# A change to a kernel

A Trainium2 kernel in raw Bass. Each change is traced through the code before it is run; then its result is given, and at the end why.

## The inputs

From the reference program:

~~~python
kernel_name = 'mk_flamingo_gated_d2_seqx_r4_b92ee8'
~~~

The reference program's inputs, by name, type and shape:

~~~text
x: float32 [16, 112, 1024]
ctx_4096: float32 [16, 375, 1024]
g_xattn: float32 [2]
g_ffn: float32 [2]
L0_xattn_Wq: float32 [1536, 1024]
L0_xattn_Wk: float32 [384, 1024]
L0_xattn_Wv: float32 [384, 1024]
L0_xattn_Wo: float32 [1024, 1536]
L0_ffn_weight_scales: float32 [1024, 64]
L0_ffn_weight_q: int32 [1024, 1024]
L1_xattn_Wq: float32 [1024, 1024]
L1_xattn_bq: float32 [1024]
L1_xattn_Wk: float32 [1024, 1024]
L1_xattn_bk: float32 [1024]
L1_ffn_W: float32 [1024, 1024]
L1_ffn_b: float32 [1024]
L1_ffn_A: float32 [64, 1024]
L1_ffn_B: float32 [1024, 64]
L1_ffn_gate_w: float32 [4, 1024]
L1_ffn_gate_b: float32 [4]
~~~

## The kernel

This version passes the check below. Parts that the changes do not touch are left out, as marked.

~~~python
from contextlib import ExitStack
import concourse.bass as bass
from concourse import mybir
F32 = mybir.dt.float32
F16 = mybir.dt.float16
BF16 = mybir.dt.bfloat16
I32 = mybir.dt.int32
ALU = mybir.AluOpType
ACT = mybir.ActivationFunctionType
AX = mybir.AxisListType
P = 128
B, Q, D = 16, 112, 1024
S = 375
R = B * Q
TILES = R // P
KD = D // P
H, KV, HD = 16, 4, 96
G = H // KV
QW, KW = H * HD, KV * HD
WA = QW + 2 * KW
KO = QW // P
KO_EARLY = 7
# ... lines 23 to 30 stand in the diff
CH = [(0, 128), (128, 128), (256, 119)]
HALF = 512
RING = 4
EPS = 1e-5
WS = 64.0
MS = 16.0
PASSES = ((0, 0), (0, 1), (1, 0))
def wait(eng, sem, value):
    if isinstance(value, int) and value <= 0:
        return
    eng.wait_ge(sem, value)
# ... lines 42 to 49 left out
def inside(t, n):
    return not isinstance(t, int) or 0 <= t < n
def rows(t, size):
    return bass.ds(t * size, size)
# ... lines 54 to 78 left out
def build(nc, x, ctx_nat, ctx_t, gates, wa, wo, q4, sc4, wq1, wk1, bq1, bk1, w1, b1, wag, wb, gate_b, out):
    qk_s = nc.dram_tensor("qk_scratch", [2, HD, H + KV, R], F16).ap()
    v_s = nc.dram_tensor("v_scratch", [R, 2, KW], F16).ap()
    o_s = nc.dram_tensor("o_scratch", [2, QW, R], F16).ap()
# ... lines 83 to 85 left out
    with ExitStack() as whole:
        def alloc(scope):
            def sb(name, shape, dt):
                return scope.enter_context(nc.sbuf_tensor(name, shape, dt))
            def pb(name, shape, dt):
                return scope.enter_context(nc.psum_tensor(name, shape, dt))
# ... lines 92 to 101 left out
        sb, _ = alloc(whole)
        ident32 = sb("ident32", [P, P], F32)
        ident = sb("ident", [P, P], F16)
# ... lines 105 to 109 left out
        with ExitStack() as mid:
            sb, _ = alloc(mid)
# ... lines 112 to 115 left out
            mm = nc.tensor.matmul
            with ExitStack() as ab:
                sb, _ = alloc(ab)
                wkv_p = sb("wkv_p", [P, 2, KD, 2 * KW], F16)
                with ExitStack() as aw:
                    sb, _ = alloc(aw)
# ... lines 122 to 131 left out
                    with ExitStack() as st:
                        sb, pb = alloc(st)
# ... lines 134 to 167 left out
                        def in_raw(n):
                            cols, parts = pieces[n][3:]
                            at = raw[:, n % RING, 0:cols]
# ... lines 171 to 178 left out
                        def _(sp):
                            for n, (src, _, _, cols, _) in enumerate(pieces):
                                wait(sp, w_lo, n - RING + 1)
                                sp.dma_start(raw[:, n % RING, 0:cols], src).then_inc(loaded[n % RING], 16)
# ... lines 183 to 186 left out
                        def _(pool):
# ... lines 188 to 194 left out
                            pool.tensor_copy(ident[:, :], ident32[:, :]).then_inc(ident_cast, 1)
# ... lines 196 to 199 left out
                        def _(act):
                            act.dma_start(gate_in[:, :], gates.to_broadcast([P, 4])).then_inc(small_loaded, 16)
# ... lines 202 to 205 left out
                            def high(n):
                                act.wait_ge(loaded[n % RING], 16 * (n // RING + 1))
                                act.activation(pieces[n][1], in_raw(n), ACT.Copy, scale=WS).then_inc(w_hi, 1)
# ... lines 209 to 226 left out
                        def _(dve):
                            def low(n):
                                _, hi_part, dst = pieces[n][0:3]
# ... lines 230 to 266 left out
                        def _(pe):
# ... lines 268 to 324 left out
                    with ExitStack() as st:
                        sb, pb = alloc(st)
# ... lines 327 to 355 left out
                        def _(sp):
# ... lines 357 to 363 left out
                            def slot(j, p, t):
# ... lines 365 to 368 left out
                                if inside(t + 2, TILES):
                                    sp.wait_ge(ytr_done, t + 1)
                                    sp.dma_start(xin[:, p, :], x[rows(t + 2, P), :]).then_inc(x_loaded[p], 16)
                                sp.wait_ge(lo, NC * (t + 1))
                                sp.dma_start(v_s[rows(t, P), :, :], val[:, p, :, :]).then_inc(v_stored[p], 16)
                            run_slots(sp, slot, TILES)
                        @block.gpsimd
                        def _(pool):
# ... lines 377 to 384 left out
                        def _(act):
                            def yT_high(p, t):
                                act.wait_ge(ytr_done, t + 1)
                                act.activation(yT[:, p, 0, :, :], tr.rearrange("p h (k r) -> p (h k) r", r=P),
                                               ACT.Copy).then_inc(yT_hi, 1)
                            yT_high(0, 0)
                            def chunk(j, p, t, c):
                                act.wait_ge(proj, NC * t + c + 1)
                                if c < HC:
                                    wait(act, htr, HC * t + c - 1)
                                    dst = nat[:, (p + c) % 2, 0, :]
                                else:
                                    wait(act, v_stored[p], 16 * j)
                                    dst = val[:, p, 0, :]
                                scale = (1.0 if c >= QW // KW else HD ** -0.5) / WS
                                act.activation(dst, pr[:, c % 3, 0:KW], ACT.Copy, scale=scale).then_inc(hi, 1)
                            def head_read(j, p, t, c):
                                if (p + c) % 2 == 0:
# ... lines 403 to 405 left out
                                    act.activation(heads[:, p, :, G * c:G * (c + 1), :],
                                                   ht[0:HD, 0, :].rearrange("d (l g r) -> d l g r", l=2, g=G),
                                                   ACT.Copy).then_inc(ht_read[0], 1)
                            def store_heads(j, p, t):
# ... lines 410 to 412 left out
                                for part in range(2):
                                    act.dma_start(qk_s[part, :, :, rows(t, P)], heads[:, p, part, :, :]).then_inc(qk_stored[p], 16)
                            def store_w4(j, p, t):
                                for n, k, h in pieces_of(j, p, t):
                                    act.wait_ge(codes_free, n + 1)
                                    act.dma_start(w4_s[:, rows(n, HALF)], w4_out[:, h, :]).then_inc(w4_stored[h], 16)
# ... lines 419 to 435 left out
                        def _(dve):
# ... lines 437 to 445 left out
                            def chunk(j, p, t, c):
# ... lines 447 to 449 left out
                                dve.scalar_tensor_tensor(out=both[:, 1, :], in0=pr[:, c % 3, 0:KW], scalar=scale,
                                                         in1=both[:, 0, :], op0=ALU.mult, op1=ALU.subtract).then_inc(lo, 1)
# ... lines 452 to 462 left out
                            def dequantize(n, k, h, part):
# ... lines 464 to 479 left out
                                if part == 5:
                                    wait(dve, w4_stored[h], 16 * k)
                                    dve.tensor_tensor(w4_out[:, h, :], mag[:, :], scale4[:, :], ALU.mult).then_inc(codes_free, 1)
# ... lines 483 to 499 left out
                        def _(pe):
# ... lines 501 to 506 left out
                            def project(j, p, t, c):
                                wait(pe, lo, NC * t + c - 2)
                                for n, (a, b) in enumerate(PASSES):
                                    for k in range(KD):
                                        last = mm(pr[:, c % 3, 0:KW], yT[:, p, a, k, :], weight(b, k, c),
                                                  start=(n == 0 and k == 0), stop=(n == 2 and k == KD - 1))
                                last.then_inc(proj, 1)
                            def head_transposes(j, p, t, c):
# ... lines 515 to 518 left out
                                for part in range(2):
                                    for g in range(G):
                                        at = slice((part * G + g) * P, (part * G + g + 1) * P)
                                        if c < QW // KW:
                                            last = pe.transpose(ht[0:HD, bank, at], nat[:, bank, part, g * HD:(g + 1) * HD], ident[:, :])
                                        elif g < G - 1:
                                            last = pe.transpose(ht[0:HD, bank, at], nat[:, bank, part, g * P:g * P + HD], ident[:, :])
                                        else:
                                            for i in range(G - 1):
                                                last = pe.transpose(ht[32 * i:32 * i + 32, bank, at],
                                                                    nat[:, bank, part, i * P + HD:(i + 1) * P], ident[:, :])
# ... lines 530 to 540 left out
                            run_slots(pe, slot, TILES)
                    retire_semaphores()
                wo_early = mid.enter_context(nc.sbuf_tensor("wo_early", [P, 2, KO_EARLY, D], F16, side="right"))
                with ExitStack() as st:
# ... lines 545 to 565 stand in the diff
                    kv_done, kv_hi, kv_lo = sem("b_kv_done"), sem("b_kv_hi"), sem("b_kv_lo")
                    top_scored, topped = sem("b_top_scored"), sem("b_topped")
                    turned, turn_free = sem("b_turned"), sem("b_turn_free")
                    row_loaded = [sem(f"b_row_loaded{i}") for i in range(2)]
                    scored, exped, p_lo = sem("b_scored"), sem("b_exped"), sem("b_p_lo")
                    pv, summed, o_read = sem("b_pv"), sem("b_summed"), sem("b_o_read")
                    o_hi, o_lo = sem("b_o_hi"), sem("b_o_lo")
                    o_stored = [sem(f"b_o_stored{i}") for i in range(2)]
                    wo_loaded, wo_hi, wo_lo = sem("b_wo_loaded"), sem("b_wo_hi"), sem("b_wo_lo")
                    def wo_chunk(b, i, odd):
                        if not isinstance(b, int) or b < B - 2:
                            return None
                        n, r = divmod(STEPS * (b - (B - 2)) + i, 2)
                        return n if r == odd and n < KO_EARLY else None
                    KEYS = [(Q + a, n) for a, n in CH] + [(0, Q)]
                    BLOCK = 3 * KD
                    READ_AT = (2, 4, 6, 9, 12, 15)
                    TOP_AT = 7
                    def projected_in(i):
# ... lines 585 to 599 stand in the diff
                        def load_qk(j, p, b):
                            wait(sp, exped, 2 * STEPS * (b - 1))
                            for part in range(2):
                                sp.dma_start(qT[0:HD, p, part, :, :], qk_s[part, :, 0:H, rows(b, Q)]).then_inc(qk_loaded[p], 16)
# ... lines 604 to 610 stand in the diff
                        def load_row(p, b, half):
                            sp.wait_ge(turn_free, rows_turn(b, half) + 1)
# ... lines 613 to 622 stand in the diff
                            sp.wait_ge(qk_stored[i], 32 * (TILES // 2))
                            sp.wait_ge(w4_stored[i], 16 * KD)
                        for n in range(2):
                            load_qk(0, n, n)
                            load_v(0, n, n)
                        load_row(0, 0, 0)
                        load_row(0, 0, 1)
                        def slot(j, p, b):
                            if inside(b - 1, B):
                                load_row(p, b, 1)
                                if inside(b + 1, B):
                                    load_qk(j, 1 - p, b + 1)
# ... lines 635 to 651 stand in the diff
                    def _(pool):
                        def split_piece(p, b, k):
                            if k == 0:
                                wait(pool, kv_done, 6 * (b - 1))
                            split_low(pool, p, b, k)
                        def prob_low(b, i):
                            n = STEPS * b + i
# ... lines 659 to 665 stand in the diff
                            pool.tensor_tensor(oo[:, g % 2, 1, :], o32[:, g % 2, :], oo[:, g % 2, 0, :],
                                               ALU.subtract).then_inc(o_lo, 1)
# ... lines 668 to 678 stand in the diff
                                    prob_low(b + 1, 0)
# ... lines 680 to 687 stand in the diff
                            if k == 0:
                                wait(act, kv_done, 6 * (b - 1))
                            split_high(act, p, b, k)
                        def block_high(p, b, k):
                            act.wait_ge(kv_done, 6 * b + k + 1)
                            if k < 3:
                                act.activation(kT[0:HD, p, 0, k, Q:SA], kv_ps[0:HD, k % 2, 0:S], ACT.Copy,
                                               scale=1.0 / WS).then_inc(kv_hi, 1)
                                act.activation(kT[32 * k:32 * k + 32, p, 0, 3, Q:SA], kv_ps[HD:P, k % 2, 0:S], ACT.Copy,
                                               scale=1.0 / WS).then_inc(kv_hi, 1)
                            else:
                                n = CH[k - 3][1]
                                act.activation(vv[0:n, p, k - 3, 0, :, 0:HD],
                                               kv_ps[0:n, k % 2, 0:KW].rearrange("s (g d) -> s g d", g=KV), ACT.Copy,
                                               scale=1.0 / WS).then_inc(kv_hi, 1)
# ... lines 703 to 709 stand in the diff
                            m = KEYS[c][1]
# ... lines 711 to 721 stand in the diff
                        row_read(0, 0)
                        block_high(0, 0, 5)
                        row_read(0, 1)
                        exponent(0, 0)
                        def wo_load(n):
                            wait(act, wo_lo, n)
                            act.dma_start(wo_in[:, :], wo[:, n, :]).then_inc(wo_loaded, 16)
                        def wo_high(n):
                            act.wait_ge(wo_loaded, 16 * (n + 1))
                            act.activation(wo_early[:, 0, n, :], wo_in[:, :], ACT.Copy, scale=WS).then_inc(wo_hi, 1)
                        def slot(j, p, b):
                            for i in range(STEPS):
                                if i == 0 and inside(b - 1, B):
                                    row_read(b, 1)
                                if i == 12 and inside(b + 1, B):
                                    row_read(b + 1, 0)
                                if i in READ_AT and inside(b + 1, B):
                                    block_high(1 - p, b + 1, READ_AT.index(i))
                                if i < STEPS - 1:
# ... lines 741 to 751 stand in the diff
                                    wo_load(wo_chunk(b, i, 0))
# ... lines 753 to 760 stand in the diff
                            dve.wait_ge(kv_hi, kv_count(b, k))
                            if k < 3:
                                dve.scalar_tensor_tensor(out=kT[0:HD, p, 1, k, Q:SA], in0=kv_ps[0:HD, k % 2, 0:S], scalar=1.0 / WS,
                                                         in1=kT[0:HD, p, 0, k, Q:SA], op0=ALU.mult, op1=ALU.subtract).then_inc(kv_lo, 1)
                                part = slice(32 * k, 32 * k + 32)
                                dve.scalar_tensor_tensor(out=kT[part, p, 1, 3, Q:SA], in0=kv_ps[HD:P, k % 2, 0:S], scalar=1.0 / WS,
                                                         in1=kT[part, p, 0, 3, Q:SA], op0=ALU.mult, op1=ALU.subtract).then_inc(kv_lo, 1)
                            else:
                                n = CH[k - 3][1]
                                dve.scalar_tensor_tensor(out=vv[0:n, p, k - 3, 1, :, 0:HD],
                                                         in0=kv_ps[0:n, k % 2, 0:KW].rearrange("s (g d) -> s g d", g=KV),
                                                         scalar=1.0 / WS, in1=vv[0:n, p, k - 3, 0, :, 0:HD],
                                                         op0=ALU.mult, op1=ALU.subtract).then_inc(kv_lo, 1)
                        def top(b, t):
                            dve.wait_ge(top_scored, H // 2 * b + t + 1)
                            dve.tensor_reduce(nmax[:, 2 * t:2 * t + 2], mx_ps[0:Q, :, 0:SA], AX.X, ALU.max,
# ... lines 777 to 800 stand in the diff
                        for t in range(4):
                            top(0, t)
                        block_low(0, 0, 4)
                        for t in range(4, 8):
                            top(0, t)
                        block_low(0, 0, 5)
                        def slot(j, p, b):
# ... lines 808 to 831 stand in the diff
                            k, r = divmod(m, BLOCK)
                            i, d = divmod(r, KD)
                            u, w = PASSES[i]
                            if m == 0:
                                pe.wait_ge(split_lo, KD * (b + 1))
                            if r == 0:
                                wait(pe, kv_lo, kv_count(b, k - 2) if k >= 2 else kv_count(b - 1, k + 4))
                            if k < 3:
                                last = mm(kv_ps[:, k % 2, 0:S], wkv_p[:, w, d, k * P:(k + 1) * P], cT[:, p, u, d, 0:S],
                                          start=(r == 0), stop=(r == BLOCK - 1))
                            else:
                                a, n = CH[k - 3]
                                last = mm(kv_ps[0:n, k % 2, 0:KW], cT[:, p, u, d, a:a + n], wkv_p[:, w, d, KW:2 * KW],
# ... lines 845 to 847 left out
                        def top_scores(j, p, b, t):
                            if t == 0:
                                pe.wait_ge(kv_hi, kv_count(b, 2))
                                pe.wait_ge(qk_loaded[p], 64 * (j + 1))
                            wait(pe, topped, H // 2 * b + t)
                            for i in range(2):
                                h = 2 * t + i
                                last = mm(mx_ps[0:Q, i, 0:SA], qT[0:HD, p, 0, h, :], kT[0:HD, p, 0, h // G, 0:SA],
                                          start=True, stop=True)
                            last.then_inc(top_scored, 1)
# ... lines 858 to 864 stand in the diff
                            g, c = divmod(i, 4)
                            a, m = KEYS[c]
                            if i == 0:
                                pe.wait_ge(kv_lo, kv_count(b, 2))
                                pe.wait_ge(ones_ready, 2)
                                pe.wait_ge(row_loaded[0], 16 * (b + 1))
                            if i == STEPS // 2:
                                pe.wait_ge(row_loaded[1], 16 * (b + 1))
                            wait(pe, exped, 2 * (n - 1))
                            for x, (u, w) in enumerate(PASSES):
                                e = HD + 1 if x == 0 else HD
# ... lines 876 to 904 stand in the diff
                            top_scores(0, 0, 0, t)
                            for m in range(4 * BLOCK + 6 * t, 4 * BLOCK + 6 * t + 6):
                                project(0, 0, m)
                            if t % 4 == 3:
                                row_turned(0, t // 4)
# ... lines 910 to 928 stand in the diff
                                    if i in (11, 15):
                                        row_turned(b + 1, i // 4 - 2)
# ... lines 931 to 940 stand in the diff
                xin = sb("c_x", [P, 2, D], F32)
                oT = sb("c_oT", [P, 2, 2, KO, P], F16)
                x1 = xin
# ... lines 944 to 956 left out
                x_ps = pb("c_x_ps", [P, 2, HALF], F32)
                f_ps = pb("c_f_ps", [P, 2, HALF], F32)
                t_ps = pb("c_t_ps", [P, 2, HALF], F32)
                tr = pb("c_tr", [P, 2, 1024], F16)
# ... lines 961 to 982 left out
                def _(sp):
                    def load(j, p, t):
# ... lines 985 to 989 left out
                        sp.dma_start(xin[:, p, :], x[rows(t, P), :]).then_inc(x_loaded[p], 16)
# ... lines 991 to 1011 left out
                def _(pool):
# ... lines 1013 to 1022 left out
                def _(act):
                    for k in range(KO - KO_EARLY):
                        act.wait_ge(w_loaded[k % 3], 16 * (k // 3 + 1))
                        act.activation(wo_late[:, 0, k, :], stage[k % 3][:, :], ACT.Copy, scale=WS).then_inc(w_hi, 1)
                    def slot(j, p, s):
                        if inside(s - 1, TILES):
                            act.wait_ge(y1tr, s)
                            act.activation(y1T[:, :], tr[:, 0, :].bitcast(BF16), ACT.Copy).then_inc(y1T_ready, 1)
                        if inside(s - 1, TILES):
                            for h in range(2):
                                act.wait_ge(f_done, 2 * (s - 1) + h + 1)
                                wait(act, x2_ready, 2 * (s - 2) + h + 1)
                                act.activation(f_b[:, h, :], f_ps[:, h, :], ACT.Copy).then_inc(f_read, 1)
                        if inside(s - 2, TILES):
                            act.wait_ge(ttr, s - 1)
                            wait(act, t_stored, 32 * (s - 2))
                            act.activation(tT[:, 0, :], tr32, ACT.Copy).then_inc(tT_hi, 1)
# ... lines 1040 to 1045 left out
                        if inside(s - 1, TILES):
                            act.wait_ge(y2tr, s)
                            act.activation(y2T[:, 0, :], tr32, ACT.Copy).then_inc(y2T_hi, 1)
# ... lines 1049 to 1053 left out
                def _(dve):
                    for k in range(KO - KO_EARLY):
                        dve.wait_ge(w_hi, k + 1)
                        dve.scalar_tensor_tensor(out=wo_late[:, 1, k, :], in0=stage[k % 3][:, :], scalar=WS,
                                                 in1=wo_late[:, 0, k, :], op0=ALU.mult, op1=ALU.subtract).then_inc(w_lo, 1)
                    def residual1(j, p, t, h):
# ... lines 1060 to 1063 left out
                        dve.scalar_tensor_tensor(out=x1[:, p, cols], in0=x_ps[:, h, :], scalar=tg_wo[:, :],
                                                 in1=xin[:, p, cols], op0=ALU.mult, op1=ALU.add).then_inc(x1_ready, 1)
                    def slot(j, p, s):
# ... lines 1067 to 1086 left out
                        if inside(s - 1, TILES):
                            dve.wait_ge(y2_ready, s)
                            dve.tensor_tensor_reduce(out=junk[:, :], in0=y2[:, :], in1=u_bc[:, :], scale=1.0, scalar=0.0,
                                                     op0=ALU.mult, op1=ALU.add, accum_out=qb[:, :]).then_inc(dotted, 1)
# ... lines 1091 to 1113 left out
                def _(pe):
                    def out_proj(j, p, t, h, first=0, end=KO):
# ... lines 1116 to 1119 left out
                        for k in range(first, end):
                            w, at = (wo_early, k) if k < KO_EARLY else (wo_late, k - KO_EARLY)
                            if isinstance(t, int) and t == 0 and k >= KO_EARLY:
                                pe.wait_ge(w_lo, at + 1)
# ... lines 1124 to 1128 left out
                    def turned(src, done):
# ... lines 1130 to 1177 left out
        with ExitStack() as st:
            sb, pb = alloc(st)
# ... lines 1180 to 1191 left out
            ex = sb("d_exp", [Q, S + 1], F32)
            pn = sb("d_prob", [Q, S + 1], F32)
            pp = sb("d_prob_p", [Q, 2, S + 1], F16)
            pT = sb("d_probT", [P, 2, 3, Q], F16)
# ... lines 1196 to 1206 left out
            s_ps = pb("d_s_ps", [P, HALF], F32)
# ... lines 1208 to 1218 left out
            scored, maxed, biased, exped = sem("d_scored"), sem("d_maxed"), sem("d_biased"), sem("d_exped")
            shifted = sem("d_shifted")
            inverted, normed, p_hi, p_lo = sem("d_inverted"), sem("d_normed"), sem("d_p_hi"), sem("d_p_lo")
# ... lines 1222 to 1235 left out
            def _(sp):
# ... lines 1237 to 1274 left out
            def _(pool):
# ... lines 1276 to 1296 left out
            def _(act):
# ... lines 1298 to 1352 left out
            def _(dve):
# ... lines 1354 to 1468 left out
            def _(pe):
# ... lines 1470 to 1584 left out
~~~

## The check

Each version is built for the chip and then run in the instruction-level simulator with its race detector on. The run must end, and the outputs must be finite and agree with the reference within bounds. A version can fail by a data race, a semaphore race, a deadlock, NaN or inf, wrong values, a read of memory that it has not written, or a refusal by the build. The simulator fills memory that was never written with NaN and refuses most reads of bytes that still belong to an earlier tile.

## Change 1, to the kernel above

~~~diff
--- before.py
+++ after.py
@@ -23,8 +23,6 @@
 SA = S + Q
 STEPS = 16
 SPLIT_AT = 7
-VW = HD + 2
-OC = G * HD // P
 LR = 64
 NG = 4
 RANKS = (8, 16, 32, 64)
@@ -545,21 +543,20 @@
                     sb, pb = alloc(st)
                     wo_in = sb("b_wo_in", [P, D], F32)
                     kT = sb("b_kT", [HD + 1, 2, 2, KV, SA + 1], F16)
-                    vv = sb("b_v", [P, 2, 4, 2, KV, VW], F16)
+                    vv = sb("b_v", [P, 2, 4, 2, KV, P], F16)
                     qT = sb("b_qT", [HD + 1, 2, 2, H, Q], F16)
                     nmax = sb("b_nmax", [Q, H], F16)
                     nrow = sb("b_nrow", [H // 2, 2, Q], F16)
                     ex = sb("b_exp", [P, 2, G * Q], F32)
-                    pT = sb("b_probT", [P, 2, 4, 2, G * Q], F16)
-                    rs = sb("b_rsum", [Q, 2, G], F32)
-                    o32 = sb("b_o32", [Q, 2, KW], F32)
-                    oo = sb("b_o", [Q, 2, 2, KW], F16)
-                    oT = sb("b_oT", [P, 2, 2 * OC * Q], F16)
+                    pT = sb("b_probT", [P, 4, 2, G * Q], F16)
+                    rs = sb("b_rsum", [HD, G * Q], F32)
+                    o32 = sb("b_o32", [HD, 2, G * Q], F32)
+                    oo = sb("b_o", [HD, 2, 2, G * Q], F16)
                     kv_ps = pb("b_kv_ps", [P, 2, HALF], F32)
                     mx_ps = pb("b_mx_ps", [P, 2, HALF], F32)
                     s_ps = pb("b_s_ps", [P, 2, HALF], F32)
-                    o_ps = pb("b_o_ps", [P, HALF], F32)
-                    tr_ps = pb("b_tr_ps", [P, 1024], F16)
+                    o_ps = pb("b_o_ps", [P, 2, HALF], F32)
+                    tr_ps = s_ps[0:H // 2, 0, G * Q:G * Q + Q // 2].bitcast(F16)
                     ones_ready = sem("b_ones_ready")
                     qk_loaded = [sem(f"b_qk_loaded{i}") for i in range(2)]
                     v_loaded = [sem(f"b_v_loaded{i}") for i in range(2)]
@@ -585,15 +582,8 @@
                         return range(12 * i, 12 * i + 12) if i < 6 else range(8 * i + 24, 8 * i + 32) if i < 15 else ()
                     def kv_count(b, k):
                         return 9 * b + (2 * k + 2 if k < 3 else k + 4)
-                    def out_turn(b, g):
-                        last = isinstance(b, int) and b == B - 1
-                        if g >= 2:
-                            return 6 * (b + 1) + g - (4 if last else 2)
-                        return 6 * b + 2 + 2 * g - (1 if g and last else 0)
                     def rows_turn(b, half):
-                        if isinstance(b, int) and b == 0:
-                            return half
-                        return 6 * (b - 1) + 3 + 2 * half
+                        return 2 * b + half
                     block = st.enter_context(nc.Block())
                     @block.sync
                     def _(sp):
@@ -604,7 +594,7 @@
                                 sp.dma_start(kT[0:HD, p, part, :, 0:Q],
                                              qk_s[part, :, H:H + KV, rows(b, Q)]).then_inc(qk_loaded[p], 16)
                         def load_v(j, p, b):
-                            wait(sp, pv, KV * (b - 1))
+                            wait(sp, pv, STEPS * (b - 1))
                             for part in range(2):
                                 sp.dma_start(vv[0:Q, p, 3, part, :, 0:HD],
                                              v_s[rows(b, Q), part, :].rearrange("r (g d) -> r g d", g=KV)).then_inc(v_loaded[p], 16)
@@ -613,10 +603,10 @@
                             sp.dma_start(qT[HD:HD + 1, p, 0, half * H // 2:(half + 1) * H // 2, :],
                                          nrow[:, half, :]).then_inc(row_loaded[half], 16)
                         def store(b, g):
-                            sp.wait_ge(turn_free, out_turn(b, g) + 1)
+                            sp.wait_ge(o_lo, KV * b + g + 1)
                             for part in range(2):
-                                dst = o_s[part, g * G * HD:(g + 1) * G * HD, rows(b, Q)].rearrange("(c k) r -> k c r", k=P)
-                                src = oT[:, g % 2, part * OC * Q:(part + 1) * OC * Q].rearrange("k (c r) -> k c r", c=OC)
+                                dst = o_s[part, g * G * HD:(g + 1) * G * HD, rows(b, Q)].rearrange("(h d) r -> d h r", d=HD)
+                                src = oo[:, g % 2, part, :].rearrange("d (h r) -> d h r", h=G)
                                 sp.dma_start(dst, src).then_inc(o_stored[g % 2], 16)
                         for i in range(2):
                             sp.wait_ge(v_stored[i], 16 * (TILES // 2))
@@ -635,17 +625,16 @@
                             if inside(b + 2, B):
                                 load_raw(sp, b + 2, b + 2)
                             if inside(b - 1, B):
-                                store(b - 1, 2)
                                 if inside(b + 1, B):
                                     load_v(j, 1 - p, b + 1)
                                 store(b - 1, 3)
                             store(b, 0)
+                            store(b, 1)
                             if inside(b + 1, B):
                                 load_row(1 - p, b + 1, 0)
-                            store(b, 1)
+                            store(b, 2)
                         run_slots(sp, slot, B)
-                        for g in (2, 3):
-                            store(B - 1, g)
+                        store(B - 1, 3)
                         for i in range(2):
                             sp.wait_ge(o_stored[i], 32 * B * KV // 2)
                     @block.gpsimd
@@ -659,7 +648,7 @@
                             g, c = divmod(i, 4)
                             m = KEYS[c][1]
                             pool.wait_ge(exped, 2 * n + 2)
-                            pool.tensor_tensor(pT[0:m, g % 2, c, 1, :], ex[0:m, i % 2, :], pT[0:m, g % 2, c, 0, :],
+                            pool.tensor_tensor(pT[0:m, c, 1, :], ex[0:m, i % 2, :], pT[0:m, c, 0, :],
                                                ALU.subtract).then_inc(p_lo, 1)
                         def out_low(b, g):
                             pool.wait_ge(o_hi, KV * b + g + 1)
@@ -668,11 +657,11 @@
                         prob_low(0, 0)
                         def slot(j, p, b):
                             for i in range(STEPS):
-                                if i % 4 == 0:
-                                    if i >= 8:
-                                        out_low(b, i // 4 - 2)
+                                if i % 4 == 3:
+                                    if i >= 7:
+                                        out_low(b, i // 4 - 1)
                                     elif inside(b - 1, B):
-                                        out_low(b - 1, i // 4 + 2)
+                                        out_low(b - 1, 3)
                                 if i < STEPS - 1:
                                     prob_low(b, i + 1)
                                 elif inside(b + 1, B):
@@ -680,8 +669,7 @@
                                 if SPLIT_AT <= i < SPLIT_AT + KD and inside(b + 2, B):
                                     split_piece(p, b + 2, i - SPLIT_AT)
                         run_slots(pool, slot, B)
-                        for g in (2, 3):
-                            out_low(B - 1, g)
+                        out_low(B - 1, 3)
                     @block.scalar
                     def _(act):
                         def split_piece(p, b, k):
@@ -703,7 +691,7 @@
                         def row_read(b, half):
                             act.wait_ge(turned, rows_turn(b, half) + 1)
                             wait(act, row_loaded[half], 16 * b)
-                            act.activation(nrow[:, half, :], tr_ps[0:H // 2, 0:Q], ACT.Copy).then_inc(turn_free, 1)
+                            act.activation(nrow[:, half, :], tr_ps, ACT.Copy).then_inc(turn_free, 1)
                         def exponent(b, i):
                             n = STEPS * b + i
                             g, c = divmod(i, 4)
@@ -711,11 +699,11 @@
                             act.wait_ge(scored, n + 1)
                             wait(act, p_lo, n - 1)
                             act.activation(ex[0:m, i % 2, :], s_ps[0:m, i % 2, 0:G * Q], ACT.Exp).then_inc(exped, 1)
-                            if c == 0:
-                                wait(act, pv, KV * b + g - 1)
-                            act.activation(pT[0:m, g % 2, c, 0, :], s_ps[0:m, i % 2, 0:G * Q], ACT.Exp).then_inc(exped, 1)
+                            wait(act, pv, n - 3)
+                            act.activation(pT[0:m, c, 0, :], s_ps[0:m, i % 2, 0:G * Q], ACT.Exp).then_inc(exped, 1)
                         def out_high(b, g):
                             act.wait_ge(o_read, KV * b + g + 1)
+                            wait(act, o_stored[g % 2], 32 * (2 * b + g // 2))
                             act.activation(oo[:, g % 2, 0, :], o32[:, g % 2, :], ACT.Copy).then_inc(o_hi, 1)
                         for k in range(5):
                             block_high(0, 0, k)
@@ -741,11 +729,11 @@
                                     exponent(b, i + 1)
                                 elif inside(b + 1, B):
                                     exponent(b + 1, 0)
-                                if i % 4 == 0:
-                                    if i >= 8:
-                                        out_high(b, i // 4 - 2)
+                                if i % 4 == 2:
+                                    if i >= 6:
+                                        out_high(b, i // 4 - 1)
                                     elif inside(b - 1, B):
-                                        out_high(b - 1, i // 4 + 2)
+                                        out_high(b - 1, 3)
                                 if SPLIT_AT <= i < SPLIT_AT + KD and inside(b + 2, B):
                                     split_piece(p, b + 2, i - SPLIT_AT)
                                 if wo_chunk(b, i, 0) is not None:
@@ -753,8 +741,7 @@
                                 if wo_chunk(b, i, 1) is not None:
                                     wo_high(wo_chunk(b, i, 1))
                         run_slots(act, slot, B)
-                        for g in (2, 3):
-                            out_high(B - 1, g)
+                        out_high(B - 1, 3)
                     @block.vector
                     def _(dve):
                         def block_low(p, b, k):
@@ -777,24 +764,18 @@
                                               negate=True).then_inc(topped, 1)
                         def out_scaled(b, g):
                             n = KV * b + g
-                            dve.wait_ge(pv, n + 1)
-                            sums = o_ps[0:Q, 0:G * VW].rearrange("q (h d) -> q h d", h=G)
-                            dve.reciprocal(rs[:, g % 2, :].rearrange("q h -> q h ()"), sums[:, :, HD:HD + 1]).then_inc(summed, 1)
-                            dve.wait_ge(summed, n + 1)
+                            dve.wait_ge(pv, STEPS * b + 4 * g + 4)
+                            for k in range(G - 1):
+                                dve.reciprocal(rs[32 * k:32 * k + 32, :], o_ps[HD:P, g % 2, 0:G * Q]).then_inc(summed, 1)
+                            dve.wait_ge(summed, 3 * n + 3)
                             wait(dve, o_lo, n - 1)
-                            dve.tensor_tensor(o32[:, g % 2, :].rearrange("q (h d) -> q h d", h=G), sums[:, :, 0:HD],
-                                              rs[:, g % 2, :].rearrange("q h -> q h ()").to_broadcast([Q, G, HD]),
-                                              ALU.mult).then_inc(o_read, 1)
-                        def out_turned(j, p, b, g):
-                            dve.wait_ge(turned, out_turn(b, g) + 1)
-                            wait(dve, o_stored[g % 2], 32 * (2 * b + g // 2))
-                            dve.tensor_copy(oT[:, g % 2, :], tr_ps[:, 0:2 * OC * Q]).then_inc(turn_free, 1)
+                            dve.tensor_tensor(o32[:, g % 2, :], o_ps[0:HD, g % 2, 0:G * Q], rs[:, :], ALU.mult).then_inc(o_read, 1)
                         def wo_low(n):
                             dve.wait_ge(wo_loaded, 16 * (n + 1))
                             dve.wait_ge(wo_hi, n + 1)
                             dve.scalar_tensor_tensor(out=wo_early[:, 1, n, :], in0=wo_in[:, :], scalar=WS,
                                                      in1=wo_early[:, 0, n, :], op0=ALU.mult, op1=ALU.subtract).then_inc(wo_lo, 1)
-                        dve.memset(vv[:, :, :, 0, :, HD:HD + 1], 1.0).then_inc(ones_ready, 1)
+                        dve.memset(vv[:, :, :, 0, :, HD:P], 1.0).then_inc(ones_ready, 1)
                         dve.memset(kT[HD:HD + 1, :, 0, :, :], 1.0).then_inc(ones_ready, 1)
                         for k in range(4):
                             block_low(0, 0, k)
@@ -808,24 +789,17 @@
                             for i in range(STEPS):
                                 if i in READ_AT and inside(b + 1, B):
                                     block_low(1 - p, b + 1, READ_AT.index(i))
-                                if i % 4 == 3:
-                                    if i >= 7:
+                                if i % 4 == 1:
+                                    if i >= 5:
                                         out_scaled(b, i // 4 - 1)
                                     elif inside(b - 1, B):
                                         out_scaled(b - 1, 3)
-                                if i % 4 == 2:
-                                    if i >= 10:
-                                        out_turned(j, p, b, i // 4 - 2)
-                                    elif inside(b - 1, B):
-                                        out_turned(j, p, b - 1, i // 4 + 2)
                                 if TOP_AT <= i < TOP_AT + 8 and inside(b + 1, B):
                                     top(b + 1, i - TOP_AT)
                                 if wo_chunk(b, i, 1) is not None:
                                     wo_low(wo_chunk(b, i, 1))
                         run_slots(dve, slot, B)
                         out_scaled(B - 1, 3)
-                        for g in (2, 3):
-                            out_turned(0, 0, B - 1, g)
                     @block.tensor
                     def _(pe):
                         def project(p, b, m):
@@ -858,7 +832,7 @@
                         def row_turned(b, half):
                             pe.wait_ge(topped, H // 2 * b + 4 * half + 4)
                             wait(pe, turn_free, rows_turn(b, half))
-                            pe.transpose(tr_ps[0:H // 2, 0:Q], nmax[:, half * H // 2:(half + 1) * H // 2],
+                            pe.transpose(tr_ps, nmax[:, half * H // 2:(half + 1) * H // 2],
                                          ident[0:Q, 0:Q]).then_inc(turned, 1)
                         def scores(j, p, b, i):
                             n = STEPS * b + i
@@ -876,29 +850,20 @@
                                 last = mm(s_ps[0:m, i % 2, 0:G * Q], kT[0:e, p, w, g, a:a + m],
                                           qT[0:e, p, u, g * G:(g + 1) * G, :], start=(x == 0), stop=(x == 2))
                             last.then_inc(scored, 1)
-                        def attend(j, p, b, g, h):
-                            if h == 0:
-                                if g == 0:
-                                    pe.wait_ge(kv_lo, kv_count(b, 5))
-                                    pe.wait_ge(v_loaded[p], 32 * (j + 1))
-                                pe.wait_ge(p_lo, STEPS * b + 4 * g + 4)
-                                wait(pe, o_read, KV * b + g)
-                            for c, (_, n) in enumerate(KEYS):
-                                for u, w in PASSES:
-                                    e = HD if w else HD + 1
-                                    last = mm(o_ps[0:Q, h * VW:h * VW + e], pT[0:n, g % 2, c, u, h * Q:(h + 1) * Q],
-                                              vv[0:n, p, c, w, g, 0:e], start=(c == 0 and u == 0 and w == 0),
-                                              stop=(c == 3 and u == 1))
-                            if h == G - 1:
-                                last.then_inc(pv, 1)
-                        def out_turned(b, g):
-                            pe.wait_ge(o_lo, KV * b + g + 1)
-                            wait(pe, turn_free, out_turn(b, g))
-                            for part in range(2):
-                                for c in range(OC):
-                                    at = (part * OC + c) * Q
-                                    last = pe.transpose(tr_ps[:, at:at + Q], oo[:, g % 2, part, c * P:(c + 1) * P], ident[0:Q, 0:Q])
-                            last.then_inc(turned, 1)
+                        def attend(j, p, b, i):
+                            g, c = divmod(i, 4)
+                            n = KEYS[c][1]
+                            if i == 0:
+                                pe.wait_ge(kv_lo, kv_count(b, 5))
+                                pe.wait_ge(v_loaded[p], 32 * (j + 1))
+                            if c == 0:
+                                wait(pe, o_read, KV * b + g - 1)
+                            pe.wait_ge(p_lo, STEPS * b + i + 1)
+                            for x, (w, u) in enumerate(PASSES):
+                                e = HD if w else P
+                                last = mm(o_ps[0:e, g % 2, 0:G * Q], vv[0:n, p, c, w, g, 0:e], pT[0:n, c, u, :],
+                                          start=(c == 0 and x == 0), stop=(c == 3 and x == 2))
+                            last.then_inc(pv, 1)
                         for m in range(4 * BLOCK):
                             project(0, 0, m)
                         for t in range(8):
@@ -910,19 +875,14 @@
                         scores(0, 0, 0, 0)
                         def slot(j, p, b):
                             for i in range(STEPS):
-                                if i >= 4:
-                                    attend(j, p, b, i // 4 - 1, i % 4)
+                                if i >= 1:
+                                    attend(j, p, b, i - 1)
                                 elif inside(b - 1, B):
-                                    attend(j - 1 + p, 1 - p, b - 1, 3, i)
+                                    attend(j - 1 + p, 1 - p, b - 1, STEPS - 1)
                                 if i < STEPS - 1:
                                     scores(j, p, b, i + 1)
                                 elif inside(b + 1, B):
                                     scores(j + p, 1 - p, b + 1, 0)
-                                if i % 4 == 2:
-                                    if i >= 10:
-                                        out_turned(b, i // 4 - 2)
-                                    elif inside(b - 1, B):
-                                        out_turned(b - 1, i // 4 + 2)
                                 if inside(b + 1, B):
                                     if TOP_AT <= i < TOP_AT + 8:
                                         top_scores(j + p, 1 - p, b + 1, i - TOP_AT)
@@ -931,10 +891,7 @@
                                     for m in projected_in(i):
                                         project(1 - p, b + 1, m)
                         run_slots(pe, slot, B)
-                        for h in range(G):
-                            attend(B // 2 - 1, 1, B - 1, 3, h)
-                        for g in (2, 3):
-                            out_turned(B - 1, g)
+                        attend(B // 2 - 1, 1, B - 1, STEPS - 1)
                 del used[:]
             with ExitStack() as st:
                 sb, pb = alloc(st)
~~~

### Trace

1. The hunks in order.
- Constants: `VW` and `OC` go.
- Buffers: `vv` rows become 128 wide; `pT` loses its `g % 2` index; `rs`, `o32`, `oo` become `[96, ..., 448]`; `oT` goes; `o_ps` takes two banks; `tr_ps` becomes an F16 view inside `s_ps` bank 0.
- `out_turn` goes; `rows_turn` is `2b + half`.
- `load_v` waits `pv >= 16(b-1)`.
- `store` waits `o_lo`, reads `oo`; SP order and tail change.
- Pool: new `pT` index; `out_low` moves to `i % 4 == 3`.
- ACT: `row_read` reads the new `tr_ps`; `exponent` waits `pv >= n-3`; `out_high` waits `o_stored`, runs at `i % 4 == 2`.
- DVE: three reciprocals; `out_turned` goes; wider ones memset; `out_scaled` at `i % 4 == 1`.
- PE: `row_turned` writes the new `tr_ps`; `attend` runs per step with swapped operands; `out_turned` goes.

2. Shapes and legality. `tr_ps` is fp32 columns 448..503, bytes 1792..2015 of bank 0, 112 F16 on partitions 0..7, aligned and even. PSUM stays at 2+2+2+2 = 8 banks. `attend` writes `[e, 448]` fp32, 1792 bytes, inside one bank. The reciprocals read partitions 96..127 and write 0..31, 32..63, 64..95; the same shift stands in `kT[32 * k:32 * k + 32, ...]` from `kv_ps[HD:P, ...]`. The `tensor_tensor` has one PSUM input and one SBUF input, both from partition 0. SBUF per partition: `vv` grows from 12544 to 16384 bytes, `pT` shrinks from 14336 to 7168, `oT` (2688) goes, `rs`, `o32`, `oo` add under 3 KiB; the net is a decrease.

3. Values in `attend`. With `(w, u)` over `PASSES`: v high × p high, v high × p low, v low × p high. Passes with `w = 0` write 128 partitions, so rows 96..127 collect the sum of p against the memset ones; `w = 1` stops at `HD` and never reads the unwritten `vv[..., 1, g, HD:P]`. The first matmul has `start` and `e = P`, covering four quadrants. `ones_ready >= 2` is waited in `scores` at `i == 0`, before any `attend`.

4. Does the transpose damage an open accumulation group? The Trainium skill, "PSUM — Partial Sum Buffer", states that a 2-byte transpose clears the written-bits of its bank. A `scores` group is three consecutive matmuls opened by `start`, and `row_turned` is issued between groups. No group is open in bank 0 then, so the values survive.

5. `pT` and `pv`. `pv` now counts steps. `exponent(n)` overwrites slot `c`, last read by `attend(n-4)`, which brings `pv` to n-3: the wait matches (n=4: 1; n=255: 252). The pool write follows `exped >= 2n+2`, hence that wait too. PE issues `attend(n-4)` before `scores(n)`, so no cycle. `load_v(b+1)` waits `pv >= 16b`, the last `attend` of batch b-1, which shares the parity; `v_loaded[p]` is needed only at `attend(b+1, 0)`.

6. `block_high(1-p, b+1, k)` for k ≥ 3 overwrites `vv` of batch b-1 at i = 9, 12, 15. ACT has by then passed `pv >= 16b+4` and more, above 16b; DVE follows through `kv_hi`. Closed.

7. The output chain, n = 4b+g. `out_scaled` waits `pv >= 16b+4g+4`. `attend` at `c == 0` waits `o_read >= n-1`, the read of the same bank by n-2. `o32` is guarded by `o_lo >= n-1`, which follows `o_hi`. `oo[:, g % 2]` is guarded by `o_stored >= 32(2b + g//2)`: b=0,g=2 gives 32, b=1,g=0 gives 64, b=15,g=3 gives 992 and the final total is 1024. Each store group is issued only after that wait has passed, so the count has one meaning. SP order: `load_row(b,1)` needs `row_read(b,1)` at ACT i=0; `store(b-1,3)` needs pool i=3; `store(b,0)` pool i=7 and is needed at ACT i=14; `store(b,1)` pool i=11; `load_row(b+1,0)` ACT i=12. No wait points forward.

8. `rs` is now single. The reciprocals of n+1 overwrite it after the `tensor_tensor` of n read it, on the same engine. Their only wait is `pv >= 16b+4g+8`; the `attend` behind it waited `o_read >= n`, which covers n-1 only. No semaphore covers the read by n; only DVE program order does, with the strict FIFO queue the PSUM page gives VectorE. For b=0, g=0→1, other DVE instructions lie between. This is a possible report, not a certain one.

9. Same bytes of `tr_ps`. `row_turned` waits `turn_free >= 2b+half`, `row_read` waits `turned >= 2b+half+1`; b=0 gives 0/1 and 1/2, b=1 gives 2/3 and 3/4. `scores` writes columns 0..447 only. Byte-wise the view is ordered.

10. Does the transpose share bank 0 with an unordered ACT read? At i = 11 PE issues `scores(b, 12)` into bank 0, which increments `scored`; then `top_scores`, then `row_turned(b+1, 0)` writes bank 0, partitions 0..7. ACT at i = 11 runs `exponent(b, 12)`: after `scored >= 16b+13` it reads `s_ps[0:128, 0, 0:448]` twice, quadrant 0 included. The transpose waits `topped >= 8(b+1)+4` and `turn_free >= 2(b+1)`. For b=0, `topped >= 12` is `top(1, 3)` at DVE i=10, and `turn_free >= 2` is the prologue `row_read(0, 1)`. Neither follows `exped` for step 12, and ACT does not wait `turned` until i = 12. A PE write and an ACT read of one bank and quadrant stand unordered. The same skill page says that two engines collide in one bank × quadrant even at disjoint columns, and that guarding goes by bank. The same holds at i = 15 with `scores(b+1, 0)`.

11. The reverse direction. `row_read(b+1, 0)` at ACT i=12 reads bank 0. `scores(b, 14)` writes bank 0 after `exped >= 2(n-1)`, completion of `exponent(b, 12)`, which precedes `row_read` on ACT and so does not cover it. A second unordered pair. In the prologue, `scores(0,0,0,0)` waits, of the two row loads, `row_loaded[0]` only, which follows `row_read(0,0)`; `row_read(0,1)` reads bank 0 after `turned >= 2`, and nothing orders it against that `scores` write. This is the earliest pair, before the first slot.

12. `o_ps` banks: DVE reads bank `g % 2` while PE writes the other, and the return to the bank waits `o_read`. Their order is clean.

13. Weighing. Counts, layouts and values hold and no wait cycle appears. The missing order in `s_ps` bank 0 is structural: `row_read(0, 1)` against `scores(0,0,0,0)` first, then the transposes at i = 11 and 15 of each batch against `exponent`. The single `rs` ranks below as possible. The pass case needs a detector that goes by bytes only. The forecast is a PSUM bank conflict reported as a data race.

Verdict before the run: it fails with a data race (chance of passing: 17 in 100).

### Result

The version failed with a data race.

~~~text
PsumBankConflict: PSUM bank conflict (core 0): Activation READ(b_s_ps) and the earlier PE WRITE(b_s_ps) both use PSUM bank 4, partitions 0-31, and nothing orders them: the earlier instruction is PE instruction #3413 and engine Activation is only synchronized with PE instructions through #3410.
Prior Instruction I-6048 :  PE Matmult out=[dt.float32@b_s_ps_set:[[1024, 128], [1, 448]]] in=[dt.float16@b_qT_set+1792:[[7168, 96], [1, 448]], dt.float16@b_kT_set+112:[[7808, 96], [1, 128]]] start_tensor_calc=False stop_tensor_calc=True tile_size=(128, 128) tile_position=(0, 0)  update:S[b_scored]++1
Current Instruction I-4422 : ACT Activation wait:S[b_turned]>=2 out=[dt.float16@b_nrow_set+112:[[224, 8], [1, 112]]] in=[dt.float16@b_s_ps_set+896:[[2048, 8], [1, 112]], 0, 1, 0] func=ActivationFunctionType.Copy  update:S[b_turn_free]++1
~~~

## Why change 1 failed

Another version passed the same check. Against the failing version (the hunks that bear on the fault; one other is left out):

~~~diff
--- before.py
+++ after.py
@@ -578,6 +578,7 @@
                     BLOCK = 3 * KD
                     READ_AT = (2, 4, 6, 9, 12, 15)
                     TOP_AT = 7
+                    TURN_AT = 11
                     def projected_in(i):
                         return range(12 * i, 12 * i + 12) if i < 6 else range(8 * i + 24, 8 * i + 32) if i < 15 else ()
                     def kv_count(b, k):
@@ -616,10 +617,9 @@
                             load_qk(0, n, n)
                             load_v(0, n, n)
                         load_row(0, 0, 0)
-                        load_row(0, 0, 1)
                         def slot(j, p, b):
+                            load_row(p, b, 1)
                             if inside(b - 1, B):
-                                load_row(p, b, 1)
                                 if inside(b + 1, B):
                                     load_qk(j, 1 - p, b + 1)
                             if inside(b + 2, B):
@@ -689,7 +689,10 @@
                                                kv_ps[0:n, k % 2, 0:KW].rearrange("s (g d) -> s g d", g=KV), ACT.Copy,
                                                scale=1.0 / WS).then_inc(kv_hi, 1)
                         def row_read(b, half):
-                            act.wait_ge(turned, rows_turn(b, half) + 1)
+                            if isinstance(b, int) and b == 0 and half == 0:
+                                act.wait_ge(turned, 1)
+                            else:
+                                act.wait_ge(scored, STEPS * b + (3 if half else TURN_AT + 2 - STEPS))
                             wait(act, row_loaded[half], 16 * b)
                             act.activation(nrow[:, half, :], tr_ps, ACT.Copy).then_inc(turn_free, 1)
                         def exponent(b, i):
@@ -709,7 +712,6 @@
                             block_high(0, 0, k)
                         row_read(0, 0)
                         block_high(0, 0, 5)
-                        row_read(0, 1)
                         exponent(0, 0)
                         def wo_load(n):
                             wait(act, wo_lo, n)
@@ -719,9 +721,9 @@
                             act.activation(wo_early[:, 0, n, :], wo_in[:, :], ACT.Copy, scale=WS).then_inc(wo_hi, 1)
                         def slot(j, p, b):
                             for i in range(STEPS):
-                                if i == 0 and inside(b - 1, B):
+                                if i == 1:
                                     row_read(b, 1)
-                                if i == 12 and inside(b + 1, B):
+                                if i == TURN_AT and inside(b + 1, B):
                                     row_read(b + 1, 0)
                                 if i in READ_AT and inside(b + 1, B):
                                     block_high(1 - p, b + 1, READ_AT.index(i))
@@ -765,6 +767,7 @@
                         def out_scaled(b, g):
                             n = KV * b + g
                             dve.wait_ge(pv, STEPS * b + 4 * g + 4)
+                            wait(dve, o_read, n)
                             for k in range(G - 1):
                                 dve.reciprocal(rs[32 * k:32 * k + 32, :], o_ps[HD:P, g % 2, 0:G * Q]).then_inc(summed, 1)
                             dve.wait_ge(summed, 3 * n + 3)
@@ -832,6 +835,8 @@
                         def row_turned(b, half):
                             pe.wait_ge(topped, H // 2 * b + 4 * half + 4)
                             wait(pe, turn_free, rows_turn(b, half))
+                            if not (isinstance(b, int) and b == 0 and half == 0):
+                                pe.wait_ge(exped, 2 * (STEPS * b + (1 if half else TURN_AT - STEPS)))
                             pe.transpose(tr_ps, nmax[:, half * H // 2:(half + 1) * H // 2],
                                          ident[0:Q, 0:Q]).then_inc(turned, 1)
                         def scores(j, p, b, i):
@@ -870,8 +875,7 @@
                             top_scores(0, 0, 0, t)
                             for m in range(4 * BLOCK + 6 * t, 4 * BLOCK + 6 * t + 6):
                                 project(0, 0, m)
-                            if t % 4 == 3:
-                                row_turned(0, t // 4)
+                        row_turned(0, 0)
                         scores(0, 0, 0, 0)
                         def slot(j, p, b):
                             for i in range(STEPS):
@@ -879,6 +883,10 @@
                                     attend(j, p, b, i - 1)
                                 elif inside(b - 1, B):
                                     attend(j - 1 + p, 1 - p, b - 1, STEPS - 1)
+                                if i == 1:
+                                    row_turned(b, 1)
+                                if i == TURN_AT and inside(b + 1, B):
+                                    row_turned(b + 1, 0)
                                 if i < STEPS - 1:
                                     scores(j, p, b, i + 1)
                                 elif inside(b + 1, B):
@@ -886,8 +894,6 @@
                                 if inside(b + 1, B):
                                     if TOP_AT <= i < TOP_AT + 8:
                                         top_scores(j + p, 1 - p, b + 1, i - TOP_AT)
-                                    if i in (11, 15):
-                                        row_turned(b + 1, i // 4 - 2)
                                     for m in projected_in(i):
                                         project(1 - p, b + 1, m)
                         run_slots(pe, slot, B)
~~~

Change 1 places `tr_ps` inside bank 0 of `s_ps` (PSUM bank 4 in the message, F16 offset 896); before, it had its own bank. The rule comes from the Trainium skill, "PSUM — Partial Sum Buffer", and the message agrees: two engines on one bank × quadrant must be ordered, even at disjoint columns.

I-4422 is the prologue `row_read(0, 1)`, waiting `turned >= 2`. I-6048 is the last matmul of `scores(0, 0, 0, 0)`, issued after that transpose (likely #3410). Of the two row loads it waits only `row_loaded[0]`, which follows `row_read(0, 0)`. Neither side waits for the other.

The repair cures it. The second half leaves the prologue. `row_turned` goes before `scores` of step 2 or 12 and waits `exped >= 2(16b+1)` or `2(16b+11)` (slot b), the end of the previous bank-0 exponent. `row_read` waits `scored >= 16b+3` or `16b+13` and precedes that step's `exponent`, whose `exped` gates the next bank-0 write. This also removes the later pairs the trace named. `wait(dve, o_read, n)` closes the reuse of `rs`.

On a chip, overlap raises `PSUM_COLLISION` and can corrupt `nrow`, by the same skill page (not run).

The trace in hindsight. Step 11 decided it, naming the reported pair as the earliest; step 10 supplied the bank rule. The result settles the doubt of step 13: between two engines in PSUM the detector goes by bank × quadrant, not bytes.

Step 8 is too wide: "No semaphore covers the read by n". In slots 0 to 14, `out_high` waits `o_read >= n+1` at ACT i = 2, 6, 10, 14, the next `block_high` (i = 4, 9, 12, 15) raises `kv_hi`, and `block_low` waits on it before the next reciprocals. Only from `out_scaled(15, 0)` on is `rs` uncovered; whether that is reported was not run.

The deciding pair of step 11 rests on printed lines. Steps 5 to 7 take slot order and parity from `run_slots`, and the claim of no wait cycle in steps 7 and 13 passes over `load_raw`, `split_high` and `split_low`; all four are left out.

To carry over. When a PSUM tensor becomes a view inside another tensor's bank, pair each of its accesses with every other engine's access to that bank and quadrant, prologue included, and find the semaphore that orders each pair; disjoint columns do not protect them.
